# A change to a kernel

A Trainium2 kernel in raw Bass. Each change is traced through the code before it is run; then its result is given, and at the end why.

## The inputs

The reference program's inputs, by name, type and shape:

~~~text
x: float32 [8192, 128]
adj: float32 [8192, 8192]
L0_gnn_gcn_w: float32 [128, 128]
L0_gnn_gcn_b: float32 [128]
L0_gnn_ln_g: float32 [128]
L0_gnn_ln_b: float32 [128]
L0_gnn_w_in: float32 [128, 512]
L0_gnn_conv_w: float32 [256, 4]
L0_gnn_conv_b: float32 [256]
L0_gnn_w_xp: float32 [256, 40]
L0_gnn_w_dt: float32 [8, 256]
L0_gnn_b_dt: float32 [256]
L0_gnn_A_log: float32 [256, 16]
L0_gnn_D_skip: float32 [256]
L0_gnn_w_out: float32 [256, 128]
L0_ffn_W_ih: float32 [512, 128]
L0_ffn_W_hh: float32 [512, 128]
L0_ffn_b_ih: float32 [512]
L0_ffn_b_hh: float32 [512]
L0_ffn_W_lin: float32 [2, 128]
L0_ffn_b_lin: float32 [2]
L0_ffn_fw_att: float32 [1, 128]
L0_ffn_bw_att: float32 [1, 128]
~~~

## The kernel

This version passes the check below. Parts that the changes do not touch are left out, as marked.

~~~python
from contextlib import ExitStack
import numpy as np
import concourse.bass as bass
from concourse import mybir
N = 8192
D = 128
P = 128
CH = 512
NC = N // CH
BLK = N // P
PB = 4
PIECES = BLK // PB
RING = 4
XG = 16
GB = BLK // XG
DIRECT = NC - 3
DI = 256
HV = DI // P
DS = 16
TAPS = 4
HALO = TAPS - 1
DR = 8
BC = 2 * DS
XPW = 3 * BC + DR
SEG = 32
WARM = 32
NSEG = N // SEG
SPC = CH // SEG
HS = NSEG // 2
BG = 2
EPS = 1e-5
TOL = 2.0 ** -21
LN_EXP = "natural_log_exp_and_others"
PARTS = 3
WSIZE = dict(gcn=D, w_in=2 * DI, w_xp=HV * XPW, w_dt=DI, w_out=HV * D, w_ih=4 * D, w_hh=4 * D)
# ... lines 36 to 39 left out
WTOT = _o
VSIZE = dict(gcn_b=1, ln_g=1, ln_b=1, conv_b=HV, conv_w=HV * TAPS, b_dt=HV, d_skip=HV, fw=1, bw=1,
             a_log=HV * DS, w_lin=2, b_lin=2)
VOFF, _o = {}, 0
for _n, _s in VSIZE.items():
    VOFF[_n] = _o
    _o += _s
VTOT = _o
SHARED = [("gcn", 0, "pre"), ("cen", 1, "pre"), ("var", 2, "pre"), ("xc0", 4, "pre"), ("xc1", 4.5, "pre"),
          ("z0", 5, "pre"), ("z1", 5.5, "pre"), ("dbc", 9, "pre"), ("dt0", 10, "pre"), ("dt1", 10.5, "pre"),
          ("out", 11.5, "post"), ("pcen", 12.5, "post"), ("pvar", 13.5, "post")]
POOL_HC = (3, 8, 10)
PRE_STEPS = sum(s[2] == "pre" for s in SHARED)
POST_STEPS = sum(s[2] == "post" for s in SHARED)
def shared_index(step, k, pre, post):
    if isinstance(k, int):
        before = PRE_STEPS * (min(k, NC + 1) - 1) + POST_STEPS * max(0, k - 3)
    else:
        before = (PRE_STEPS + POST_STEPS) * k - (PRE_STEPS + 3 * POST_STEPS)
    names = [s[0] for s in SHARED if (pre and s[2] == "pre") or (post and s[2] == "post")]
    return before + names.index(step)
def drains(k):
    return isinstance(k, int) and k >= NC
def planned(k, s, stage):
    late = dict(pre=8, post=16)[stage]
    if not drains(k) or s < late:
        return s
    return None if s == late else s - 1
def wait(eng, sem, value):
    if not (isinstance(value, int) and value <= 0):
        eng.wait_ge(sem, value)
def hc_count(cs, n, on_pool):
    per = len(POOL_HC) if on_pool else DS - len(POOL_HC)
    if isinstance(cs, int) and cs >= NC - 2:
        assert on_pool
        return per * (NC - 2) + DS * (cs - (NC - 2)) + n + 1
    return per * cs + sum((m in POOL_HC) == on_pool for m in range(n + 1))
def build(nc, adj_t, x_rows, x_t, weights, vectors, lstm_bias, out_t):
    F32, BF, I32 = mybir.dt.float32, mybir.dt.bfloat16, mybir.dt.int32
    ALU, ACT, AX = mybir.AluOpType, mybir.ActivationFunctionType, mybir.AxisListType
    x1_dram = nc.dram_tensor("x1_scratch", (NC, P, CH), F32, kind="Internal").ap()
    xl_dram = nc.dram_tensor("xl_scratch", (NC, P, CH), F32, kind="Internal").ap()
    ctx = ExitStack()
    with ctx:
        def sb(name, shape, dt=F32):
            return ctx.enter_context(nc.sbuf_tensor(name, shape, dt))
        def sem(name):
            return ctx.enter_context(nc.semaphore(name))
# ... lines 88 to 100 left out
        bc_parts = [sb(f"bc_parts{i}", [PARTS * BC, CH], BF) for i in range(2)]
        bc_mid = sb("bc_mid", [PARTS * BC, CH], BF)
# ... lines 103 to 107 left out
        WORK = 29 * 1024 + 128
        work = sb("work", [P, WORK])
        at = [0]
        def carve(n):
            a = at[0]
            at[0] += n
            assert at[0] <= WORK, at[0]
            return work[:, a:a + n]
        def halves(ap):
            return ap.rearrange("p (h t) -> p h t", h=HV)
# ... lines 118 to 125 left out
        dtu = [halves(carve(W2)) for _ in range(2)]
# ... lines 127 to 129 left out
        wa, wb, wc, wd = (halves(carve(W2)) for _ in range(4))
        m1, ht, sq, rs = (carve(CH) for _ in range(4))
        dbc, r1 = carve(CH), carve(CH)
# ... lines 133 to 138 left out
        def by_token(ap):
            return ap.rearrange("p h (s t) -> p h s t", s=SPC)
        def by_step(ap):
            return ap.rearrange("p h (t s) -> p h s t", s=SPC)
        sq_rows = work[:, 0:GB * D].rearrange("p (b d) -> p b d", d=D)
        stat = work[:, 4096:4096 + 4 * BLK].rearrange("p (k b) -> p k b", k=4)
        at[0] = 0
# ... lines 146 to 148 left out
        at[0] = pre_only
# ... lines 150 to 171 left out
        def by_chunk_seg(ap):
            return ap.rearrange("p (c s) -> p c s", s=SPC)
        def W(name, lo=0, hi=None):
            o = WOFF[name]
            return w_sb[:, o + lo:o + (WSIZE[name] if hi is None else hi)]
        def V(name, i=0):
            return v_sb[:, VOFF[name] + i:VOFF[name] + i + 1]
        bank = [ctx.enter_context(nc.psum_tensor(f"bank{i}", [P, CH], F32)) for i in range(8)]
# ... lines 180 to 184 left out
        b_bank = [bank[3], bank[4]]
# ... lines 186 to 190 left out
        def sems(names):
            return [sem(n) for n in names.split()]
# ... lines 193 to 205 left out
        high_ready, r1_ready, mid_rounded, mid_ready, low_ready = sems("high_ready r1_ready mid_rounded mid_ready low_ready")
        pos_dt, exp_dt, one_dt, log_dt = sems("pos_dt exp_dt one_dt log_dt")
        rem_dt, sum_dt, dt_ready, dtu_ready = sems("rem_dt sum_dt dt_ready dtu_ready")
        b_ready, c_ready, da_ready, dbu_done = sems("b_ready c_ready da_ready dbu_done")
# ... lines 210 to 223 left out
        def iterations(eng, step):
            def flags(k):
                return k < NC, 1 <= k <= NC, 2 <= k <= NC + 1, 3 <= k <= NC + 2
            for k in range(4):
                step(k, k % 2, *flags(k))
            with eng.Fori(4, NC - 1, 2) as k:
                step(k, 0, True, True, True, True)
                step(k + 1, 1, True, True, True, True)
            for k in range(NC, NC + 3):
                step(k, k % 2, *flags(k))
        def wait_hc(eng, cs, n):
            if n < 0:
                cs, n = cs - 1, n + DS
            if isinstance(cs, int) and cs < 0:
                return
            if n in POOL_HC or (isinstance(cs, int) and cs >= NC - 2):
                eng.wait_ge(pool_hc_done, hc_count(cs, n, True))
            else:
                eng.wait_ge(hc_done, hc_count(cs, n, False))
        def make_xl(eng, ops, k):
            eng.wait_ge(prstd_ready, k - 2)
            if isinstance(k, int) and k - 3 >= DIRECT:
                dest = xls[:, k - 3, :]
                eng.wait_ge(adj_used, PIECES * NC)
            else:
                dest = xlc
                wait(eng, xl_stored, 16 * (k - 3))
            ops.tensor_tensor(out=dest, in0=xd, in1=prs, op=ALU.mult).then_inc(xl_ready, 1)
            if isinstance(k, int) and k - 3 >= DIRECT:
                eng.wait_ge(xl_ready, k - 2)
                ops.memset(xls[0:1, k - 3, :], 1.0).then_inc(xl_one, 1)
        @block.sync
        def _(sp):
            def load_x(g):
                cols = slice(g * GB * D, (g + 1) * GB * D)
                sp.dma_start(xh[:, cols], x_rows[:, cols]).then_inc(x_in[g], 16)
# ... lines 260 to 295 left out
        def _(pe):
            def fold_bias():
                pe.wait_ge(mixed_copied, NC)
                pe.wait_ge(fold_ready, 6)
                pe.wait_ge(bias_loaded, 16)
                nc.tensor.matmul(mixed[:, :], less_first[:, :], W("w_ih"), start=True, stop=False)
                nc.tensor.matmul(mixed[:, :], first_row[:, :], bias_rows[:, :], start=False, stop=True).then_inc(folded, 1)
            def step(k, par, adj, pre, scan, post):
# ... lines 304 to 311 left out
                def shared_step(name):
                    i = shared_index(name, k, pre, post)
                    wait(pe, shared_read, i)
                    out = shared[:, :]
                    if name == "gcn":
                        pe.wait_ge(mixed_copied, k)
                        ins = [(W("gcn"), m1)]
                    elif name == "cen":
                        ins = [(cen_w[:, :], ht)]
                    elif name == "var":
                        pe.wait_ge(squared, k)
                        ins = [(mean_w[:, :], sq)]
                    elif name in ("xc0", "xc1", "z0", "z1"):
                        b = ("xc0", "xc1", "z0", "z1").index(name)
                        pe.wait_ge(h_ready, k)
                        ins = [(W("w_in", b * P, (b + 1) * P), ht)]
                    elif name == "dbc":
                        pe.wait_ge(u_ready, k)
                        out = shared[0:XPW, :]
                        ins = [(W("w_xp", h * XPW, (h + 1) * XPW), u[1 - par][:, h, :]) for h in range(HV)]
                    elif name in ("dt0", "dt1"):
                        h = int(name[2])
                        o = WOFF["w_dt"] + h * P
                        ins = [(w_sb[0:XPW, o:o + P], dbc[0:XPW, :])]
                    elif name == "out":
                        pe.wait_ge(y_ready, k - 2)
                        ins = [(W("w_out", h * D, (h + 1) * D), yp[:, h, :]) for h in range(HV)]
                    elif name == "pcen":
                        ins = [(cen_w[:, :], x1c)]
                    else:
                        pe.wait_ge(psq_ready, k - 2)
                        ins = [(mean_w[:, :], psq)]
                    for n, (a, b) in enumerate(ins):
                        last = nc.tensor.matmul(out, a, b, start=(n == 0), stop=(n == len(ins) - 1))
                    last.then_inc(shared_written, 1)
                def spread(bank_, ready, row, n):
                    nc.tensor.matmul(bank_[n % 2][:, :], sel[:, row * P:(row + 1) * P],
                                     bc_parts[par][:, :], start=True, stop=True).then_inc(ready, 1)
                def spread_c(n):
                    if drains(k) and (cs > NC - 2 or n >= 1):
                        pe.wait_ge(c_copied, hc_count(cs, n - 1, True))
                    elif n >= 2 and n - 2 in POOL_HC:
                        pe.wait_ge(c_copied, hc_count(cs, n - 2, True))
                    else:
                        wait_hc(pe, cs, n - 2)
                    spread(c_bank, c_ready, DS + n, 0 if drains(k) else n)
                def spread_b(n):
                    wait(pe, dbu_done, DS * cs + (n - 1))
                    spread(b_bank, b_ready, n, n)
                def mid_slot(s):
                    shared_steps(s, 0.5)
                    if scan and s > 0:
                        spread_c(s)
                def state_sum(n, c):
                    if n == 0:
                        pe.wait_ge(w_ih_ready, 1)
                        pe.wait_ge(ident_ready, 2)
                        pe.wait_ge(y_skip, k - 2)
                    wait_hc(pe, c, n)
                    for h in range(HV):
                        last = nc.tensor.matmul(y_bank[h][:, :], ident, hc[n % 2][:, h, :], start=(n == 0),
                                                stop=(n == DS - 1))
                    last.then_inc(y_summed, 1)
                def shared_steps(s, part):
                    for name, slot, stage in SHARED:
                        now = planned(k, s, stage)
                        if now is not None and slot == now + part and (pre if stage == "pre" else post):
                            shared_step(name)
                for s in range(16):
                    if scan and s == 0:
                        pe.wait_ge(low_ready, cs + 1)
                        pe.wait_ge(mid_ready, cs + 1)
                        spread_b(0)
                    if scan and s < DS - 1:
                        spread_b(s + 1)
                    if scan and s == 0:
                        spread_c(0)
                    shared_steps(s, 0)
                    if adj:
                        if s == 0:
                            wait(pe, mixed_copied, k)
                        r = s % RING
                        if not scan:
# ... lines 395 to 419 left out
            def inputs(t, b):
                return xls[:, b * (NC // 2):(b + 1) * (NC // 2), bass.ds(t * SPC, SPC)]
            def input_part(t, tau_par, b, alone=False):
                for q in range(3):
                    last = nc.tensor.matmul(cell_gates[b][tau_par][:, q * HS:(q + 1) * HS], W("w_ih", q * D, (q + 1) * D),
                                            inputs(t, b), start=(q == 0), stop=alone and q == 2, skip_group_check=True)
                if alone:
                    last.then_inc(gates_ready, 1)
            def out_part(t, b, alone=False):
                last = nc.tensor.matmul(out_gate[b][:, 0:HS], W("w_ih", 3 * D, 4 * D), inputs(t, b), start=True, stop=alone)
                if not alone:
                    last = nc.tensor.matmul(out_gate[b][:, 0:HS], W("w_hh", 3 * D, 4 * D), hs[:, t, b * HS:(b + 1) * HS],
                                            start=False, stop=True)
                last.then_inc(out_gate_ready, 1)
            def hidden_part(t, tau_par, b, done):
                wait(pe, hid_ready, done)
                for q in range(3):
                    last = nc.tensor.matmul(cell_gates[b][tau_par][:, q * HS:(q + 1) * HS], W("w_hh", q * D, (q + 1) * D),
                                            hs[:, t, b * HS:(b + 1) * HS],
                                            start=False, stop=(q == 2), skip_group_check=True)
                last.then_inc(gates_ready, 1)
                out_part(t, b)
            def logits(u, q, earlier):
                pe.wait_ge(wsel_ready, earlier + u + 1)
                nc.tensor.matmul(l_bank[q][:, 0:NSEG], wlin, hs[:, u + 1, :], start=True, stop=True).then_inc(logit_ready, 1)
            def two_steps(t, done, first, last_pair, from_zero=False, earlier=None):
                for e in range(2):
                    for b in range(2):
                        if not (from_zero and e == 0):
                            hidden_part(t + e, e, b, 0 if first and e == 0 else done + 2 * (t + e) + (b - 1))
                        if earlier is not None and b == 1 and not (first and e == 0):
                            logits(t + (e - 1), 1 - e, earlier)
                        if not (last_pair and e == 1):
                            input_part(t + e + 1, 1 - e, b)
            def run_steps(begin, done, from_zero=False, earlier=None):
                two_steps(begin, done, True, False, from_zero, earlier)
                with pe.Fori(begin + 2, SEG - 3, 2) as t:
                    two_steps(t, done, False, False, False, earlier)
                two_steps(SEG - 2, done, False, True, False, earlier)
# ... lines 459 to 481 left out
        def _(act):
# ... lines 483 to 500 left out
            def step(k, par, adj, pre, scan, post):
                cs, q = k - 2, 1 - par
                def written(name):
                    act.wait_ge(shared_written, shared_index(name, k, pre, post) + 1)
                def pre_part(s):
# ... lines 506 to 521 left out
                    def tap(i, dest):
                        for h in range(HV):
                            if i == 0:
                                last = nc.scalar.activation(dest[:, h, :], xc[q][:, h, i:i + CH], ACT.Identity,
                                                            bias=V("conv_b", h), scale=V("conv_w", h * TAPS + i))
                            else:
                                last = nc.scalar.activation(dest[:, h, :], xc[q][:, h, i:i + CH], ACT.Copy,
                                                            scale=V("conv_w", h * TAPS + i))
                        last.then_inc(tap_ready, 1)
# ... lines 531 to 548 left out
                    if s == 8:
                        act.wait_ge(tap_done, HALO * k)
                        nc.scalar.activation(u[q], wd, ACT.Silu).then_inc(u_ready, 1)
                        act.wait_ge(shared_read, shared_index("z1", k, pre, post) + 1)
                        nc.scalar.activation(sz[q], sz[q], ACT.Silu).then_inc(sz_ready, 1)
                        act.preload_act_table_set(LN_EXP)
                    if s == 9:
                        written("dbc")
                        nc.scalar.activation(dbc[0:XPW, :], shared[0:XPW, :], ACT.Copy).then_inc(shared_read, 1)
                        act.wait_ge(shared_read, shared_index("dbc", k, pre, post) + 1)
                        nc.scalar.activation(bc_parts[q][:, :], dbc[0:PARTS * BC, :], ACT.Copy).then_inc(high_ready, 1)
                    if s == 10:
                        for h in range(HV):
                            written(f"dt{h}")
                            nc.scalar.activation(wa[:, h, :], shared[:, :], ACT.Relu, bias=V("b_dt", h)).then_inc(pos_dt, 1)
                            nc.scalar.activation(wb[:, h, :], shared[:, :], ACT.Abs, bias=V("b_dt", h)).then_inc(shared_read, 1)
                    if s == 11:
                        act.wait_ge(shared_read, shared_index("dt1", k, pre, post) + 1)
                        nc.scalar.activation(wb, wb, ACT.Exp, scale=-1.0).then_inc(exp_dt, 1)
                        act.wait_ge(exp_dt, k)
                        nc.scalar.activation(wc, wb, ACT.Identity, bias=1.0).then_inc(one_dt, 1)
                        act.wait_ge(one_dt, k)
                        nc.scalar.activation(wd, wc, ACT.Ln).then_inc(log_dt, 1)
                    if s == 12:
                        act.wait_ge(r1_ready, k)
                        nc.scalar.activation(bc_mid[:, :], r1[0:PARTS * BC, :], ACT.Copy).then_inc(mid_rounded, 1)
                        act.wait_ge(mid_rounded, k)
                        nc.scalar.activation(bc_parts[q][BC:2 * BC, :], bc_mid[BC:2 * BC, :], ACT.Copy).then_inc(mid_ready, 1)
                def post_part(s):
                    if s == 0:
                        for h in range(HV):
                            last = nc.scalar.activation(yv[:, h, :], u[q][:, h, :], ACT.Copy, scale=V("d_skip", h))
                        last.then_inc(skip_ready, 1)
                    if s == 13:
                        act.wait_ge(shared_read, shared_index("out", k, pre, post) + 1)
                        act.dma_start(x1_dram[k - 3], x1c).then_inc(x1_stored, 16)
                        wait(act, xl_ready, k - 3)
                        written("pcen")
                        nc.scalar.activation(psq, shared[:, :], ACT.Square).then_inc(psq_ready, 1)
                        nc.scalar.activation(xd, shared[:, :], ACT.Copy).then_inc(shared_read, 1)
                    if s == 14:
                        written("pvar")
                        nc.scalar.activation(prs, shared[:, :], ACT.Ln, bias=eps[:, :]).then_inc(shared_read, 1)
                        act.wait_ge(shared_read, shared_index("pvar", k, pre, post) + 1)
                        nc.scalar.activation(prs, prs, ACT.Exp, scale=-0.5).then_inc(prstd_ready, 1)
                def copy_c(n):
                    act.wait_ge(c_ready, DS * cs + n + 1)
                    if drains(k):
                        act.wait_ge(adj_used, PIECES * NC)
                        wait_hc(act, cs, n - 2)
                        dest = c_sb[n % 2]
                    else:
                        wait(act, pool_hc_done, hc_count(cs, n, True) - 1)
                        dest = c_one
                    nc.scalar.activation(dest, c_bank[0 if drains(k) else n % 2][:, :], ACT.Copy).then_inc(c_copied, 1)
                def save_state(c, n):
                    act.wait_ge(scan_done, HV * DS * c + HV * (n + 1))
                    nc.scalar.activation(hstate[:, HV * n:HV * n + HV], hb[n % 2][:, :, CH - 1],
                                         ACT.Copy).then_inc(state_saved, 1)
                for s in range(16):
# ... lines 609 to 616 left out
                    if scan:
                        if s == 0:
                            act.wait_ge(dt_ready, cs + 1)
                        for h in range(HV):
                            wait(act, scan_done, HV * DS * cs + (HV * (s - 1) + h + 1))
                            nc.scalar.activation(da[h], dt[par][:, h, :], ACT.Exp,
                                                 scale=a_neg[:, h * DS + s:h * DS + s + 1]).then_inc(da_ready, 1)
# ... lines 624 to 640 left out
            def cell_step(t, e, done):
                for b in range(2):
                    act.wait_ge(gates_ready, done + b + 1)
                    g = cell_gates[b][e]
                    nc.scalar.activation(tg_c_half[:, b, 0, :], g[:, 2 * HS:3 * HS], ACT.Tanh)
                    nc.scalar.activation(sg[b][:, 0:2 * HS], g[:, 0:2 * HS], ACT.Sigmoid).then_inc(sg_ready, 1)
                    act.wait_ge(out_gate_ready, done + b + 1)
                    nc.scalar.activation(sg[b][:, 2 * HS:3 * HS], out_gate[b][:, 0:HS], ACT.Sigmoid)
                    act.wait_ge(cell_ready, done + b + 1)
                    nc.scalar.activation(tc[b], c_st[:, b * HS:(b + 1) * HS], ACT.Tanh).then_inc(tc_ready, 1)
            def double(u, q, earlier):
                act.wait_ge(a_ready, earlier + u + 1)
                nc.scalar.activation(h2[q], hs[:, u + 1, :], ACT.Copy, scale=2.0).then_inc(h2_ready, 1)
# ... lines 654 to 673 left out
        def _(pool):
            nc.gpsimd.memset(sel[:, :], 0.0).then_inc(sel_ready, 1)
            view = sel[:, :].rearrange("p (n m) -> p n m", m=P)
            for g in range(PARTS):
                pool.wait_ge(sel_ready, g + 1)
                nc.gpsimd.affine_select(out=view, in_=view, compare_op=ALU.not_equal, fill=1.0, base=-BC * g,
                                        pattern=[[-1, BC], [0, P]], channel_multiplier=1).then_inc(sel_ready, 1)
            nc.gpsimd.memset(cen_w[:, :], -1.0 / D).then_inc(cen_ready, 1)
            pool.wait_ge(cen_ready, 1)
            nc.gpsimd.affine_select(out=cen_w[:, :], in_=cen_w[:, :], compare_op=ALU.not_equal, fill=1.0 - 1.0 / D, base=0,
                                    pattern=[[-1, P]], channel_multiplier=1).then_inc(cen_ready, 1)
            nc.gpsimd.memset(first_row[:, :], 0.0).then_inc(fold_ready, 1)
            nc.gpsimd.memset(less_first[:, :], 0.0).then_inc(fold_ready, 1)
            pool.wait_ge(fold_ready, 2)
            nc.gpsimd.memset(first_row[:, 0:1], 1.0).then_inc(fold_ready, 1)
            nc.gpsimd.affine_select(out=less_first[:, :], in_=less_first[:, :], compare_op=ALU.not_equal, fill=1.0, base=0,
                                    pattern=[[-1, P]], channel_multiplier=1).then_inc(fold_ready, 1)
            pool.wait_ge(fold_ready, 4)
            nc.gpsimd.memset(less_first[0:1, :], -1.0).then_inc(fold_ready, 1)
            pool.wait_ge(fold_ready, 5)
            nc.gpsimd.memset(less_first[:, 0:1], 0.0).then_inc(fold_ready, 1)
            pool.wait_ge(consts_in, 32)
            def step(k, par, adj, pre, scan, post):
                cs, q = k - 2, 1 - par
                def add_tap(s):
                    i = s - 4
                    pool.wait_ge(tap_ready, TAPS * (k - 1) + (i + 1))
                    if i > 1:
                        pool.wait_ge(tap_done, HALO * (k - 1) + (i - 1))
                    nc.gpsimd.tensor_tensor(out=wd, in0=wd, in1=(wa, wb, wc)[i - 1], op=ALU.add).then_inc(tap_done, 1)
                def pre_part(s):
                    if drains(k):
                        return
                    if s == 12:
                        pool.wait_ge(log_dt, k)
                        pool.wait_ge(rem_dt, k)
                        nc.gpsimd.tensor_tensor(out=wb, in0=wd, in1=wb, op=ALU.subtract).then_inc(sum_dt, 1)
                    if s == 13:
                        pool.wait_ge(sum_dt, k)
                        pool.wait_ge(pos_dt, HV * k)
                        nc.gpsimd.tensor_tensor(out=dt[q], in0=wa, in1=wb, op=ALU.add).then_inc(dt_ready, 1)
                    if s == 14:
                        pool.wait_ge(dt_ready, k)
                        nc.gpsimd.tensor_tensor(out=dtu[q], in0=dt[q], in1=u[q], op=ALU.mult).then_inc(dtu_ready, 1)
                def post_part(s):
                    if s == 0 and not drains(k):
                        pool.wait_ge(y_added, (DS - 1) * (k - 2))
                        pool.wait_ge(skip_ready, k - 2)
                        nc.gpsimd.tensor_tensor(out=yv, in0=yv, in1=acc, op=ALU.add).then_inc(y_skip, 1)
                        pool.wait_ge(y_skip, k - 2)
                        pool.wait_ge(sz_ready, k - 2)
                        nc.gpsimd.tensor_tensor(out=by_step(yp), in0=by_token(yv), in1=by_token(sz[q]), op=ALU.mult).then_inc(y_ready, 1)
                    if s == 15 and not (isinstance(k, int) and k == NC + 2):
                        make_xl(pool, nc.gpsimd, k)
                def add(n):
                    wait_hc(pool, cs, n)
                    if n == 1:
                        wait_hc(pool, cs, 0)
                    if n > 1:
                        pool.wait_ge(y_added, (DS - 1) * cs + (n - 1))
                    nc.gpsimd.tensor_tensor(out=acc, in0=hc[0] if n == 1 else acc, in1=hc[n % 2],
                                            op=ALU.add).then_inc(y_added, 1)
                def make_hc(n):
                    pool.wait_ge(c_copied, hc_count(cs, n, True))
                    pool.wait_ge(scan_done, HV * DS * cs + HV * (n + 1))
                    if drains(k):
                        if n < 2:
                            pool.wait_ge(y_added, (DS - 1) * (NC - 2))
                        wait(pool, y_summed, DS * (cs - (NC - 2)) + (n - 1))
                    elif n >= 2:
                        pool.wait_ge(y_added, (DS - 1) * cs + max(n - 2, 1))
                    else:
                        wait(pool, y_added, (DS - 1) * cs + (n - 1))
                    c = c_sb[n % 2] if drains(k) else c_one
                    nc.gpsimd.tensor_tensor(out=hc[n % 2], in0=hb[n % 2], in1=c.unsqueeze(1).broadcast_to([P, HV, CH]),
                                            op=ALU.mult).then_inc(pool_hc_done, 1)
                if isinstance(k, int) and k == NC + 1:
                    pool.wait_ge(xls_in, 16)
                    nc.gpsimd.memset(xls[0:1, 0:DIRECT, :], 1.0).then_inc(xl_one, 1)
                if drains(k) and k == NC:
                    pool.wait_ge(adj_used, PIECES * NC)
                    nc.gpsimd.memset(ident, 0.0).then_inc(ident_ready, 1)
                    pool.wait_ge(ident_ready, 1)
                    nc.gpsimd.affine_select(out=ident, in_=ident, compare_op=ALU.not_equal, fill=1.0, base=0,
                                            pattern=[[-1, P]], channel_multiplier=1).then_inc(ident_ready, 1)
                for s in range(16):
                    if post and s == 0:
                        post_part(s)
                    if scan and not drains(k) and s >= 1 and s - 1 in POOL_HC:
                        make_hc(s - 1)
                    if pre and s in (5, 6, 7):
                        add_tap(s)
                    if scan and drains(k):
                        make_hc(s)
                    elif scan and s >= 2:
                        add(s - 1)
                    if pre:
                        pre_part(s)
                    if post and s > 0:
                        post_part(planned(k, s, "post"))
                if scan and not drains(k):
                    add(DS - 1)
            iterations(pool, step)
            pass_no = pool.alloc_register("pool_pass")
            go_on = pool.alloc_register("pool_go")
            pool.reg_mov(pass_no, 0)
            pool.reg_mov(go_on, 1)
            pool.sem_inc(a_ready, 2)
            pool.wait_ge(x1_in, 16)
            with pool.While(lambda: pool.snap(go_on)):
                pn = pool.snap(pass_no)
                with pool.Fori(0, SEG - 1, 2) as t:
                    for e in range(2):
                        cols = bass.ds((t + e) * SPC, SPC)
                        pool.wait_ge(h2_ready, SEG * pn + (t + e + 1))
                        nc.gpsimd.tensor_tensor(out=final[:, :, cols], in0=by_chunk_seg(h2[e]), in1=x1_all[:, :, cols],
                                                op=ALU.add).then_inc(a_ready, 1)
                pool.wait_ge(flag_ready, pn + 1)
                pool.sem_inc(flag_seen, 1)
# ... lines 793 to 795 left out
        def _(dve):
# ... lines 797 to 801 left out
            def blocks(g):
                return slice(GB * g, GB * g + GB)
            def spread(k, g):
                return stat[:, k, blocks(g)].unsqueeze(2).broadcast_to([P, GB, D])
            def centre(g):
                dve.wait_ge(x_in[g], 16)
                nc.vector.reduce_sum(stat[:, 0, blocks(g)], xn[:, blocks(g), :], axis=AX.X).then_inc(row_sum, 1)
                dve.wait_ge(row_sum, g + 1)
                nc.vector.tensor_scalar(stat[:, 0, blocks(g)], stat[:, 0, blocks(g)], 1.0 / D, None, ALU.mult).then_inc(row_mean, 1)
                dve.wait_ge(row_mean, g + 1)
                nc.vector.tensor_tensor(out=xn[:, blocks(g), :], in0=xn[:, blocks(g), :], in1=spread(0, g),
                                        op=ALU.subtract).then_inc(row_centred, 1)
            centre(0)
            for g in range(XG):
# ... lines 816 to 820 left out
                nc.vector.tensor_tensor(out=xn[:, blocks(g), :], in0=xn[:, blocks(g), :], in1=spread(3, g),
                                        op=ALU.mult).then_inc(xn_ready, 1)
                if g == 0:
                    centre(1)
            dve.wait_ge(init_done, 1)
            nc.vector.tensor_scalar(a_neg[:, :], a_neg[:, :], -1.0, None, ALU.mult).then_inc(init_done, 1)
            n = [0]
            def link(ins):
                n[0] += 1
                ins.then_inc(check_step, 1)
                dve.wait_ge(check_step, n[0])
            def step(k, par, adj, pre, scan, post):
                cs, q = k - 2, 1 - par
                def written(name):
                    dve.wait_ge(shared_written, shared_index(name, k, pre, post) + 1)
                def side_part(slot):
                    s, t = planned(k, slot, "pre"), planned(k, slot, "post")
                    if drains(k):
                        if post and slot == (1 if k == NC else 2):
                            finish_y()
                        if pre and s in (12, 13, 14):
                            make_dt(s)
                    if post and t == 12:
                        written("out")
                        dve.wait_ge(xt_in[q], 8 * (k - 3 - q) + 16)
                        wait(dve, x1_stored, 16 * (k - 3))
                        nc.vector.tensor_tensor(out=x1c, in0=xt[q], in1=shared[:, :], op=ALU.add).then_inc(shared_read, 1)
                    if pre and s == 3:
                        dve.wait_ge(rstd_ready, k)
                        nc.vector.tensor_tensor(out=ht, in0=ht, in1=shared[:, :], op=ALU.mult).then_inc(shared_read, 1)
                    if pre and s == 10:
                        dve.wait_ge(high_ready, k)
                        nc.vector.tensor_tensor(out=r1[0:PARTS * BC, :], in0=dbc[0:PARTS * BC, :], in1=bc_parts[q][:, :],
                                                op=ALU.subtract).then_inc(r1_ready, 1)
                    if pre and s == 12 and not drains(k):
                        dve.wait_ge(one_dt, k)
                        nc.vector.scalar_tensor_tensor(out=wb, in0=wc, scalar=-1.0, in1=wb, op0=ALU.add,
                                                       op1=ALU.subtract).then_inc(rem_dt, 1)
                    if pre and s == 13:
                        dve.wait_ge(mid_rounded, k)
                        nc.vector.tensor_tensor(out=bc_parts[q][2 * BC:3 * BC, :], in0=r1[2 * BC:3 * BC, :],
                                                in1=bc_mid[2 * BC:3 * BC, :], op=ALU.subtract).then_inc(low_ready, 1)
                def finish_y():
                    dve.wait_ge(skip_ready, k - 2)
                    if k == NC:
                        dve.wait_ge(y_added, (DS - 1) * (NC - 2))
                        nc.vector.tensor_tensor(out=yv, in0=yv, in1=acc, op=ALU.add).then_inc(y_skip, 1)
                    else:
                        dve.wait_ge(y_summed, DS * (k - NC))
                        for h in range(HV):
                            last = nc.vector.tensor_tensor(out=yv[:, h, :], in0=yv[:, h, :], in1=y_bank[h][:, :], op=ALU.add)
                        last.then_inc(y_skip, 1)
                    dve.wait_ge(y_skip, k - 2)
                    dve.wait_ge(sz_ready, k - 2)
                    nc.vector.tensor_tensor(out=by_step(yp), in0=by_token(yv), in1=by_token(sz[q]), op=ALU.mult).then_inc(y_ready, 1)
                def make_dt(s):
                    if s == 12:
                        dve.wait_ge(log_dt, k)
                        nc.vector.scalar_tensor_tensor(out=wb, in0=wc, scalar=-1.0, in1=wb, op0=ALU.add,
                                                       op1=ALU.subtract).then_inc(rem_dt, 1)
                        dve.wait_ge(rem_dt, k)
                        nc.vector.tensor_tensor(out=wb, in0=wd, in1=wb, op=ALU.subtract).then_inc(sum_dt, 1)
                    if s == 13:
                        dve.wait_ge(sum_dt, k)
                        dve.wait_ge(pos_dt, HV * k)
                        nc.vector.tensor_tensor(out=dt[q], in0=wa, in1=wb, op=ALU.add).then_inc(dt_ready, 1)
                    if s == 14:
                        dve.wait_ge(dt_ready, k)
                        nc.vector.tensor_tensor(out=dtu[q], in0=dt[q], in1=u[q], op=ALU.mult).then_inc(dtu_ready, 1)
                def both(ap):
                    return ap[:, :].unsqueeze(1).broadcast_to([P, HV, CH])
                def make_dbu(n):
                    dve.wait_ge(b_ready, DS * cs + n + 1)
                    wait(dve, scan_done, HV * (DS * cs + n - 1) if isinstance(cs, int) else HV * DS * cs + HV * (n - 1))
                    nc.vector.tensor_tensor(out=dbu[n % 2], in0=dtu[par], in1=both(b_bank[n % 2]),
                                            op=ALU.mult).then_inc(dbu_done, 1)
                def make_hc(n):
                    dve.wait_ge(c_ready, DS * cs + n + 1)
                    dve.wait_ge(scan_done, HV * DS * cs + HV * (n + 1))
                    wait(dve, y_added, (DS - 1) * cs + (max(n - 2, 1) if n >= 2 else n - 1))
                    nc.vector.tensor_tensor(out=hc[n % 2], in0=hb[n % 2], in1=both(c_bank[n % 2]),
                                            op=ALU.mult).then_inc(hc_done, 1)
                def after_scan(n):
                    if not drains(k) and n not in POOL_HC:
                        make_hc(n)
                def lstm_setup():
                    dve.wait_ge(adj_used, PIECES * NC)
                    dve.wait_ge(dtu_ready, NC)
                    nc.vector.memset(hs[:, 0, :], 0.0)
                    if WARM < SEG:
# ... lines 911 to 979 left out
            with dve.While(lambda: dve.snap(go_on)):
# ... lines 981 to 983 left out
                def select(u, q):
                    dve.wait_ge(logit_ready, done + u + 1)
                    nc.vector.scalar_tensor_tensor(out=wsel[q], in0=l_bank[q][:, 0:NSEG], scalar=tie, in1=hs[:, u + 1, :],
                                                   op0=ALU.is_gt, op1=ALU.mult).then_inc(wsel_ready, 1)
                def accumulate(u, q):
                    dve.wait_ge(wsel_ready, done + u + 3)
                    nc.vector.tensor_tensor(out=cum[q], in0=cum[1 - q], in1=wsel[q], op=ALU.add).then_inc(cum_ready, 1)
                def own_term(u, q):
                    cols = bass.ds(u * SPC, SPC)
                    dve.wait_ge(a_ready, done + u + 3)
                    nc.vector.scalar_tensor_tensor(out=final[:, :, cols], in0=by_chunk_seg(wsel[q]), scalar=negfw,
                                                   in1=final[:, :, cols], op0=ALU.mult, op1=ALU.add).then_inc(e_ready, 1)
                def sum_term(u, q):
                    cols = bass.ds(u * SPC, SPC)
                    dve.wait_ge(e_ready, done + u + 1)
                    dve.wait_ge(cum_ready, SEG * pn + pn + u + 2)
                    nc.vector.scalar_tensor_tensor(out=final[:, :, cols], in0=by_chunk_seg(cum[q]), scalar=fwbw,
                                                   in1=final[:, :, cols], op0=ALU.mult, op1=ALU.add).then_inc(fin_ready, 1)
                def side(u, q):
                    return [lambda: select(u, q), lambda: accumulate(u, q), lambda: own_term(u, q), lambda: sum_term(u, q)]
                base = checks * pn + links_before
                k = [0]
                def then(ins):
                    k[0] += 1
                    ins.then_inc(check_step, 1)
                    dve.wait_ge(check_step, base + k[0])
# ... lines 1010 to 1018 left out
                E = NSEG - 1
# ... lines 1020 to 1053 left out
_INS = ["adj_t", "x_rows", "x_t", "weights", "vectors", "lstm_bias"]
def kernel(**inputs):
# ... lines 1056 to 1060 left out
    def by_half(v):
        v = v.reshape(HV, P, -1)
        return np.concatenate([v[h] for h in range(HV)], axis=1)
# ... lines 1064 to 1069 left out
    def col(v):
        return v.reshape(P, 1)
# ... lines 1072 to 1084 left out
    args = [nc.dram_tensor(n, arrays[n].shape, mybir.dt.from_np(arrays[n].dtype), kind="ExternalInput").ap() for n in _INS]
    out = nc.dram_tensor("out_t", (NC, P, CH), mybir.dt.float32, kind="ExternalOutput").ap()
# ... lines 1087 to 1091 left out
~~~

## The check

Each version is built for the chip and then run in the instruction-level simulator with its race detector on. The run must end, and the outputs must be finite and agree with the reference within bounds. A version can fail by a data race, a semaphore race, a deadlock, NaN or inf, wrong values, a read of memory that it has not written, or a refusal by the build. The simulator fills memory that was never written with NaN and refuses most reads of bytes that still belong to an earlier tile. The race detector takes semaphore waits and drains, with what follows from them, as order. Queue order serves between TensorE's matmuls and transposes, except in the row-tile case below; on another engine it does not order a compute instruction's write after an earlier compute instruction's read, whatever the distance. It also counts as data races, when nothing orders them, two engines on one PSUM bank and 32-partition quadrant, reads included; two matmuls from different row tiles of one tiling mode into one bank and quadrant; and two Pool instructions in which different Q7 cores both read or both write the same 16 partitions, the cores being counted from each operand's start partition. A wait on an engine's compute instruction covers its earlier compute instructions. Most reads of SBUF or PSUM bytes last written under another tensor's name are refused, padding included.

## Change 1, to the kernel above

~~~diff
--- before.py
+++ after.py
@@ -47,7 +47,7 @@
 VTOT = _o
 SHARED = [("gcn", 0, "pre"), ("cen", 1, "pre"), ("var", 2, "pre"), ("xc0", 4, "pre"), ("xc1", 4.5, "pre"),
           ("z0", 5, "pre"), ("z1", 5.5, "pre"), ("dbc", 9, "pre"), ("dt0", 10, "pre"), ("dt1", 10.5, "pre"),
-          ("out", 11.5, "post"), ("pcen", 12.5, "post"), ("pvar", 13.5, "post")]
+          ("out", 11.5, "post"), ("pcen", 13.5, "post"), ("pvar", 14.5, "post")]
 POOL_HC = (3, 8, 10)
 PRE_STEPS = sum(s[2] == "pre" for s in SHARED)
 POST_STEPS = sum(s[2] == "post" for s in SHARED)
@@ -344,9 +344,9 @@
                     for n, (a, b) in enumerate(ins):
                         last = nc.tensor.matmul(out, a, b, start=(n == 0), stop=(n == len(ins) - 1))
                     last.then_inc(shared_written, 1)
-                def spread(bank_, ready, row, n):
+                def spread(bank_, ready, row, n, rows=bc_parts[par]):
                     nc.tensor.matmul(bank_[n % 2][:, :], sel[:, row * P:(row + 1) * P],
-                                     bc_parts[par][:, :], start=True, stop=True).then_inc(ready, 1)
+                                     rows[:, :], start=True, stop=True).then_inc(ready, 1)
                 def spread_c(n):
                     if drains(k) and (cs > NC - 2 or n >= 1):
                         pe.wait_ge(c_copied, hc_count(cs, n - 1, True))
@@ -355,13 +355,22 @@
                     else:
                         wait_hc(pe, cs, n - 2)
                     spread(c_bank, c_ready, DS + n, 0 if drains(k) else n)
-                def spread_b(n):
-                    wait(pe, dbu_done, DS * cs + (n - 1))
-                    spread(b_bank, b_ready, n, n)
+                def spread_b(s):
+                    if s < DS - 2 and scan:
+                        wait(pe, dbu_done, DS * cs + (s + 1))
+                        spread(b_bank, b_ready, s + 2, s)
+                    if s >= DS - 2 and pre:
+                        n = s - (DS - 2)
+                        if n == 0:
+                            pe.wait_ge(low_ready, k)
+                            pe.wait_ge(mid_ready, k)
+                        wait(pe, dbu_done, DS * (k - 1) + (n - 1))
+                        spread(b_bank, b_ready, n, n, bc_parts[1 - par])
                 def mid_slot(s):
                     shared_steps(s, 0.5)
                     if scan and s > 0:
                         spread_c(s)
+                    spread_b(s)
                 def state_sum(n, c):
                     if n == 0:
                         pe.wait_ge(w_ih_ready, 1)
@@ -378,12 +387,6 @@
                         if now is not None and slot == now + part and (pre if stage == "pre" else post):
                             shared_step(name)
                 for s in range(16):
-                    if scan and s == 0:
-                        pe.wait_ge(low_ready, cs + 1)
-                        pe.wait_ge(mid_ready, cs + 1)
-                        spread_b(0)
-                    if scan and s < DS - 1:
-                        spread_b(s + 1)
                     if scan and s == 0:
                         spread_c(0)
                     shared_steps(s, 0)
@@ -579,14 +582,14 @@
                         for h in range(HV):
                             last = nc.scalar.activation(yv[:, h, :], u[q][:, h, :], ACT.Copy, scale=V("d_skip", h))
                         last.then_inc(skip_ready, 1)
-                    if s == 13:
+                    if s == 14:
                         act.wait_ge(shared_read, shared_index("out", k, pre, post) + 1)
                         act.dma_start(x1_dram[k - 3], x1c).then_inc(x1_stored, 16)
                         wait(act, xl_ready, k - 3)
                         written("pcen")
                         nc.scalar.activation(psq, shared[:, :], ACT.Square).then_inc(psq_ready, 1)
                         nc.scalar.activation(xd, shared[:, :], ACT.Copy).then_inc(shared_read, 1)
-                    if s == 14:
+                    if s == 15:
                         written("pvar")
                         nc.scalar.activation(prs, shared[:, :], ACT.Ln, bias=eps[:, :]).then_inc(shared_read, 1)
                         act.wait_ge(shared_read, shared_index("pvar", k, pre, post) + 1)
@@ -702,19 +705,21 @@
                         pool.wait_ge(tap_done, HALO * (k - 1) + (i - 1))
                     nc.gpsimd.tensor_tensor(out=wd, in0=wd, in1=(wa, wb, wc)[i - 1], op=ALU.add).then_inc(tap_done, 1)
                 def pre_part(s):
-                    if drains(k):
-                        return
+                    if s == 10:
+                        pool.wait_ge(high_ready, k)
+                        nc.gpsimd.tensor_tensor(out=r1[0:PARTS * BC, :], in0=dbc[0:PARTS * BC, :], in1=bc_parts[q][:, :],
+                                                op=ALU.subtract).then_inc(r1_ready, 1)
                     if s == 12:
-                        pool.wait_ge(log_dt, k)
+                        pool.wait_ge(pos_dt, HV * k)
                         pool.wait_ge(rem_dt, k)
-                        nc.gpsimd.tensor_tensor(out=wb, in0=wd, in1=wb, op=ALU.subtract).then_inc(sum_dt, 1)
+                        nc.gpsimd.tensor_tensor(out=wa, in0=wa, in1=wb, op=ALU.subtract).then_inc(sum_dt, 1)
                     if s == 13:
                         pool.wait_ge(sum_dt, k)
-                        pool.wait_ge(pos_dt, HV * k)
-                        nc.gpsimd.tensor_tensor(out=dt[q], in0=wa, in1=wb, op=ALU.add).then_inc(dt_ready, 1)
-                    if s == 14:
-                        pool.wait_ge(dt_ready, k)
-                        nc.gpsimd.tensor_tensor(out=dtu[q], in0=dt[q], in1=u[q], op=ALU.mult).then_inc(dtu_ready, 1)
+                        pool.wait_ge(log_dt, k)
+                        nc.gpsimd.tensor_tensor(out=dt[q], in0=wa, in1=wd, op=ALU.add).then_inc(dt_ready, 1)
+                def make_dtu():
+                    pool.wait_ge(dt_ready, k)
+                    nc.gpsimd.tensor_tensor(out=dtu[q], in0=dt[q], in1=u[q], op=ALU.mult).then_inc(dtu_ready, 1)
                 def post_part(s):
                     if s == 0 and not drains(k):
                         pool.wait_ge(y_added, (DS - 1) * (k - 2))
@@ -723,8 +728,6 @@
                         pool.wait_ge(y_skip, k - 2)
                         pool.wait_ge(sz_ready, k - 2)
                         nc.gpsimd.tensor_tensor(out=by_step(yp), in0=by_token(yv), in1=by_token(sz[q]), op=ALU.mult).then_inc(y_ready, 1)
-                    if s == 15 and not (isinstance(k, int) and k == NC + 2):
-                        make_xl(pool, nc.gpsimd, k)
                 def add(n):
                     wait_hc(pool, cs, n)
                     if n == 1:
@@ -763,16 +766,18 @@
                         make_hc(s - 1)
                     if pre and s in (5, 6, 7):
                         add_tap(s)
+                    if pre:
+                        pre_part(planned(k, s, "pre"))
                     if scan and drains(k):
                         make_hc(s)
                     elif scan and s >= 2:
                         add(s - 1)
-                    if pre:
-                        pre_part(s)
-                    if post and s > 0:
-                        post_part(planned(k, s, "post"))
+                    if pre and planned(k, s, "pre") == 13:
+                        make_dtu()
                 if scan and not drains(k):
                     add(DS - 1)
+                if post and not (isinstance(k, int) and k == NC + 2):
+                    make_xl(pool, nc.gpsimd, k)
             iterations(pool, step)
             pass_no = pool.alloc_register("pool_pass")
             go_on = pool.alloc_register("pool_go")
@@ -838,9 +843,7 @@
                     if drains(k):
                         if post and slot == (1 if k == NC else 2):
                             finish_y()
-                        if pre and s in (12, 13, 14):
-                            make_dt(s)
-                    if post and t == 12:
+                    if post and t == 13:
                         written("out")
                         dve.wait_ge(xt_in[q], 8 * (k - 3 - q) + 16)
                         wait(dve, x1_stored, 16 * (k - 3))
@@ -848,11 +851,7 @@
                     if pre and s == 3:
                         dve.wait_ge(rstd_ready, k)
                         nc.vector.tensor_tensor(out=ht, in0=ht, in1=shared[:, :], op=ALU.mult).then_inc(shared_read, 1)
-                    if pre and s == 10:
-                        dve.wait_ge(high_ready, k)
-                        nc.vector.tensor_tensor(out=r1[0:PARTS * BC, :], in0=dbc[0:PARTS * BC, :], in1=bc_parts[q][:, :],
-                                                op=ALU.subtract).then_inc(r1_ready, 1)
-                    if pre and s == 12 and not drains(k):
+                    if pre and s == 12:
                         dve.wait_ge(one_dt, k)
                         nc.vector.scalar_tensor_tensor(out=wb, in0=wc, scalar=-1.0, in1=wb, op0=ALU.add,
                                                        op1=ALU.subtract).then_inc(rem_dt, 1)
@@ -873,20 +872,6 @@
                     dve.wait_ge(y_skip, k - 2)
                     dve.wait_ge(sz_ready, k - 2)
                     nc.vector.tensor_tensor(out=by_step(yp), in0=by_token(yv), in1=by_token(sz[q]), op=ALU.mult).then_inc(y_ready, 1)
-                def make_dt(s):
-                    if s == 12:
-                        dve.wait_ge(log_dt, k)
-                        nc.vector.scalar_tensor_tensor(out=wb, in0=wc, scalar=-1.0, in1=wb, op0=ALU.add,
-                                                       op1=ALU.subtract).then_inc(rem_dt, 1)
-                        dve.wait_ge(rem_dt, k)
-                        nc.vector.tensor_tensor(out=wb, in0=wd, in1=wb, op=ALU.subtract).then_inc(sum_dt, 1)
-                    if s == 13:
-                        dve.wait_ge(sum_dt, k)
-                        dve.wait_ge(pos_dt, HV * k)
-                        nc.vector.tensor_tensor(out=dt[q], in0=wa, in1=wb, op=ALU.add).then_inc(dt_ready, 1)
-                    if s == 14:
-                        dve.wait_ge(dt_ready, k)
-                        nc.vector.tensor_tensor(out=dtu[q], in0=dt[q], in1=u[q], op=ALU.mult).then_inc(dtu_ready, 1)
                 def both(ap):
                     return ap[:, :].unsqueeze(1).broadcast_to([P, HV, CH])
                 def make_dbu(n):
~~~

### Trace

1. Hunks, in order.
   - `SHARED`: `pcen` moves to slot 13.5 and `pvar` to 14.5; the list order and counts stay.
   - PE `spread` gains `rows`.
   - PE `spread_b(s)` is rebuilt and called from `mid_slot`. It touches `b_bank` (banks 3 and 4), `b_ready`, `dbu_done`, `bc_parts`, `low_ready` and `mid_ready`.
   - The PE block at `s == 0` goes, with its two waits.
   - ACT `post_part` slots 13 and 14 become 14 and 15 (`psq`, `xd`, `prs`).
   - Pool `pre_part` takes over `r1`, regroups the dt sum (`wa`, `wb`, `wd`, `dt`) and now runs in drains too. `dtu` becomes `make_dtu`.
   - Pool `make_xl` moves to the end of the step.
   - The Pool loop puts `pre_part` before `make_hc`/`add`.
   - DVE: the `out` read moves to t = 13; the `r1` block and `make_dt` go; `rem_dt` is made in drains as well.

2. Does the `b_ready` numbering survive? Step k = 1 (pre only) issues n = 0 and 1 at s = 14 and 15, giving counts 1 and 2 for chunk 0. Step 2 (cs = 0) issues rows 2..15 at s = 0..13, giving 3..16, then rows 0 and 1 of chunk 1. `make_dbu(n)` waits `DS * cs + n + 1`, so row n of chunk cs is exactly that count. At k = 16 = NC, `pre` still holds and chunk 15 gets rows 0 and 1; k = 17 issues rows 2..15 and `pre` is false. Total 256. The numbering agrees.

3. Is a bank overwritten before DVE has read it? Row s+2 goes to bank s%2 after `dbu_done` reaches `DS * cs + (s + 1)`, meaning dbu 0..s are done. For n = 0 at s = 14 the count is 16(k-1)-1, covering dbu 14 of the previous chunk, the last user of `b_bank[0]`. For n = 1 it is 16(k-1), covering dbu 15. At k = 1 the values are -1 and 0, which `wait` skips; no dbu precedes. Any use of banks 3 and 4 in the lines left out cannot be seen.

4. Which `bc_parts` does the early spread read, and is it complete? Pre writes `bc_parts[q]` with q = 1-par, and the call passes `bc_parts[1 - par]`; next step par flips, so the default matches. The removed waits `low_ready, cs + 1` in step k+1 equal `low_ready, k` in step k, which remains, as does `mid_ready`. The high part follows: low waits `mid_rounded`, which ACT issues after `r1_ready`, which Pool issues after `high_ready`. The C spreads come later on PE. Closed.

5. Does moving `r1` to Pool leave DVE unordered? DVE's low subtraction waits only `mid_rounded, k`, but ACT does `act.wait_ge(r1_ready, k)` before that instruction. So both the r1 data and Pool's read of `bc_parts[q]` precede DVE's write there.
   For reuse, Pool at k+1 writes `r1` after `high_ready, k+1`. ACT's high copy needs `written("dbc")`, and PE issues dbc of k+1 after waiting `low_ready, k`. DVE's old read is therefore ordered; ACT's old read is earlier on ACT. `dbc` is rewritten by ACT after it waited `r1_ready`. All operands are SBUF and start at partition 0 with 96 rows, so each Q7 core keeps its own partitions; the Trainium skill's GPSIMD page forbids only PSUM here.

6. dt arithmetic. Old: wa + (wd - rem). New: (wa - rem) + wd. The expressions are equal apart from rounding; when relu is 0 both give wd - rem. rem is the rounding residue of 1 + exp, so the difference is around an fp32 ulp.
   Ordering: s = 12 waits `pos_dt, HV * k` and `rem_dt, k`; s = 13 waits `sum_dt, k` and `log_dt, k`. Every input has a wait. Pool's write of `wa` follows its own tap reads because ACT's Relu came after `tap_done, HALO * k`. The next writers of wa..wd are ACT taps of k+1, after ACT's `dt_ready, cs + 1` at s = 0, which is k there.

7. `dt[q]` and `dtu[q]` reuse. `log_dt, k` comes after ACT's last `da` of step k-1, the older reader of `dt[q]`. `rem_dt, k` comes after DVE's dbu work of step k-1, the older reader of `dtu[q]`. `make_dtu` waits `dt_ready, k`. DVE's wait for `dtu_ready` before the first dbu is not in the printed part of `step`; the semaphore keeps one increment per k. Since Pool alone now increments `sum_dt`, `dt_ready` and `dtu_ready`, their counts have one source.

8. Deadlock, middle step. Does Pool's new early waiting close a cycle?
   - s = 10 blocks on `high_ready` before add(9): ACT s = 9 needs PE dbc, which needs taps from Pool s = 7. DVE `make_hc(11)` is the first to need add(9), and ACT's `da(9)` needs scan 8, hence nothing beyond hc(6).
   - s = 12 blocks on `rem_dt` before add(11): DVE slot 12 needs ACT s = 11. On DVE `make_hc(13)` is the first to need add(11).
   - s = 13 needs `log_dt` from ACT s = 11.
   No cycle.

9. Does PE at mid 14 wait on someone waiting on it? `low_ready` comes from DVE slot 13, needing PE no later than c(13) and `out` at mid 11. `pcen` at mid 13 needs DVE t = 13, the same relation as mid 12 with t = 12 before. `pvar` at mid 14 needs ACT s = 14, also the same shift. The next `gcn` needs ACT s = 15, which needs no next-step PE work. Relative PE order of C(s), B(s+2), C(s+1) is retained.

10. Drain, k = 16. `planned` puts pre 10, 12, 13 at raw 11, 13, 14. Pool raw 11 does r1 (ACT high at raw 10), then hc(11). ACT mid is raw 13 and DVE low raw 14; PE needs it at raw mid 14, after c(14). Pool raw 13 needs `rem_dt` from DVE raw 13, which needs ACT raw 12. `make_dtu` at raw 14 follows hc(14), needing scan 14 and state sums through 12. `lstm_setup` waits `dtu_ready, NC`; its call site is left out, but DVE's own dtu formerly sat at raw 15, so a call no earlier than that leaves scan 14 ahead of it. `pre_part(None)` at raw 8 is harmless.

11. `make_xl` at the step's end waits `prstd_ready, k - 2` from ACT s = 15. ACT waits `xl_ready, k - 3` at s = 14 before rewriting `xd`, and before `prs` at 15. `x1c` is read by pcen and the store after `shared_read` of out, and rewritten after `x1_stored`. k = NC+2 is still excluded.

12. Weighing: every removed wait has a successor, and no printed cycle appears. The riskiest new access is the early spread of rows 0 and 1 from `bc_parts[1 - par]`, closed by `pe.wait_ge(low_ready, k)` and `pe.wait_ge(mid_ready, k)` with the `dbu_done` wait. What remains is slot placement in the unseen loops. The forecast is a pass.

Verdict before the run: it passes the check (chance of passing: 72 in 100).

### Result

The version passed the check. It also gave the right result on a Trainium2 chip.

## Why change 1 passed

A near version failed with a data race:

~~~text
RaceCondition: Serialization hazard (Pool instruction with Q7 core 4 reading SBUF partitions 64-79 then Pool instruction with Q7 core 0 reading SBUF partitions 64-79): the earlier instruction is Pool instruction #22 and engine Pool is only synchronized with Pool instructions through #21 when the current instruction issues; two Q7 cores both reading, or both writing, the same 16 SBUF partitions at the same time can corrupt data and hang the Pool engine (seen on trn2 hardware). Make the Pool engine wait for the earlier instruction's completion before it issues the current one.
Earlier instruction:
[cut]
~~~

From that version to this one:

~~~diff
--- before.py
+++ after.py
@@ -715,7 +715,4 @@
                         nc.gpsimd.tensor_tensor(out=wa, in0=wa, in1=wb, op=ALU.subtract).then_inc(sum_dt, 1)
                     if s == 13:
-                        pool.wait_ge(mid_rounded, k)
-                        nc.gpsimd.tensor_tensor(out=bc_parts[q][2 * BC:3 * BC, :], in0=r1[2 * BC:3 * BC, :],
-                                                in1=bc_mid[2 * BC:3 * BC, :], op=ALU.subtract).then_inc(low_ready, 1)
                         pool.wait_ge(sum_dt, k)
                         pool.wait_ge(log_dt, k)
@@ -859,4 +856,8 @@
                         nc.vector.scalar_tensor_tensor(out=wb, in0=wc, scalar=-1.0, in1=wb, op0=ALU.add,
                                                        op1=ALU.subtract).then_inc(rem_dt, 1)
+                    if pre and s == 13:
+                        dve.wait_ge(mid_rounded, k)
+                        nc.vector.tensor_tensor(out=bc_parts[q][2 * BC:3 * BC, :], in0=r1[2 * BC:3 * BC, :],
+                                                in1=bc_mid[2 * BC:3 * BC, :], op=ALU.subtract).then_inc(low_ready, 1)
                 def finish_y():
                     dve.wait_ge(skip_ready, k - 2)
~~~

The easiest place to break was the Pool work of steps 10 to 13. Change 1 moves the `r1` subtraction to Pool as `out=r1[0:PARTS * BC, :]`. It starts at partition 0, as do the full-tile `wa`, `dt` and `dtu` operations, so Pool core k meets the same 16 partitions in each.

The third split stays on DVE: `nc.vector.tensor_tensor(out=bc_parts[q][2 * BC:3 * BC, :], in0=r1[2 * BC:3 * BC, :], ...)`. With `BC = 32` it covers partitions 64 to 95. The near version issued it on Pool at `s == 13`, where counting from start 64 gives core 0 partitions 64-79. In an operation starting at 0 those belong to core 4. That is the message's pair: core 4 reading, then core 0 reading.

Its `mid_rounded` wait covered `r1` through ACT's `r1_ready` wait, but not the later subtraction into `wa`; `pool.wait_ge(sum_dt, k)` came only afterwards. Instruction #22 is likely that `wa` subtraction. The two differing hunks move just this operation to DVE.

The rule, from the check and the message, is that two Pool instructions whose different cores both read the same 16 partitions need a completion wait. Early B spreads are kept right by `pe.wait_ge(low_ready, k)`, `pe.wait_ge(mid_ready, k)` and the `dbu_done` waits.

The trace in hindsight. Step 5 decided the Pool question: the moved `r1` operands "start at partition 0 with 96 rows". It did not say that the third split would break this if it followed `r1` to Pool, and step 12 ranked the early spread as riskiest instead. Steps 2 to 4 carry that spread: recounted, `dbu_done` at 16(k-1)-1 and 16(k-1) covers dbu 14 and 15.

Steps 3, 7, 8 and 10 lean on left-out lines: other users of banks 3 and 4, DVE's `dtu_ready` wait, the scan and slot order, and the call of `lstm_setup`. The pass settles these for the simulated run; the separate chip run gave the right result.

To carry over. When an elementwise operation on a partition slice moves to Pool, count the Q7 cores from its start partition and check that a completion wait covers each earlier Pool instruction in which another core reads, or writes, the same 16 partitions.
